# A change to a kernel

A Trainium2 kernel in raw Bass. Each change is traced through the code before it is run; then its result is given, and at the end why.

## The inputs

From the reference program:

~~~python
kernel_name = 'mk_gnn_resnorm_d2_gnn_r8_43d098'
~~~

The reference program's inputs, by name, type and shape:

~~~text
x: float32 [6250, 128]
src: int32 [100000]
dst: int32 [100000]
edge_attr_64: float32 [100000, 64]
edge_weight: float32 [100000]
L0_gnn_Wm: float32 [257, 128]
L0_gnn_bm: float32 [128]
L0_gnn_W1: float32 [256, 128]
L0_gnn_b1: float32 [128]
L0_gnn_W2: float32 [128, 128]
L0_gnn_b2: float32 [128]
L1_gnn_node_att_W: float32 [3, 128, 128]
L1_gnn_rel_att_W: float32 [3, 128, 128]
L1_gnn_rel_att_W1: float32 [3, 64, 128]
L1_gnn_rel_att_b1: float32 [3, 128]
L1_gnn_rel_att_W2: float32 [3, 128]
L1_gnn_rel_att_b2: float32 [3]
L1_gnn_node_fc_W: float32 [128, 128]
L1_gnn_node_fc_b: float32 [128]
L1_gnn_edge_fc_W: float32 [64, 64]
L1_gnn_edge_fc_b: float32 [64]
L1_gnn_out_fc_W: float32 [256, 128]
L1_gnn_out_fc_b: float32 [128]
L1_gnn_gate_W: float32 [128, 1]
L1_gnn_gate_b: float32 [1]
~~~

## The kernel

This version passes the check below. Parts that the changes do not touch are left out, as marked.

~~~python
from collections import namedtuple
from contextlib import ExitStack
import concourse.bass as bass
from concourse import mybir
F32 = mybir.dt.float32
I32 = mybir.dt.int32
BF16 = mybir.dt.bfloat16
F32R = mybir.dt.float32r
ALU = mybir.AluOpType
ACT = mybir.ActivationFunctionType
X = mybir.AxisListType.X
P = 128
# ... lines 13 to 15 left out
W = 32
JC = 8
JP = JC * P
# ... lines 19 to 28 left out
BIG = float(2.0 ** 100)
# ... lines 30 to 45 left out
    def add(self, ins):
        self.n += 1
        ins.then_inc(self.sem, 1)
        return self.n
    def wait(self, n=None):
# ... lines 51 to 70 left out
def tensors(nc, ctx):
# ... lines 72 to 75 left out
    t["ident"], t["shift"] = t["shift_ident"][:, 1:1 + P], t["shift_ident"][:, 0:P]
# ... lines 77 to 84 left out
    t["tile_of_job"] = sb("tile_of_job", [P, JC], I32)
# ... lines 86 to 92 left out
    t["banks"] = ctx.enter_context(nc.psum_tensor("banks", [P, 8, 512], F32))
# ... lines 94 to 97 left out
class Carve:
    def __init__(self, region):
        self.region, self.at = region, 0
    def __call__(self, cols, dt=F32, parts=P):
        words = cols if dt in (F32, I32) else -(-cols // 2)
        ap = self.region[0:parts, self.at:self.at + words]
# ... lines 104 to 106 left out
class RunsInput:
    def __init__(self, nc, ctx, new_sems, t):
# ... lines 109 to 112 left out
        self.ca = ca = region(nc, ctx, "b_region", 8190)
# ... lines 114 to 118 left out
        self.weT, self.w1, self.be = ca(2 * DE, parts=DE), ca(M * P, parts=DE), ca(1, parts=DE)
# ... lines 120 to 125 left out
        self.att, self.rel = ow(M * P), ow(M * P)
# ... lines 127 to 141 left out
    def load_out_weights(self, sp, i):
        for to, src in ((self.att.rearrange("p (m f) -> p m f", m=M), i["attT"].rearrange("m j d -> j m d")),
                        (self.rel.rearrange("p (m f) -> p m f", m=M), i["relT"].rearrange("m j d -> j m d")),
# ... lines 145 to 154 left out
def phase_tables(nc, new_sems, t, i, d, runs, block):
# ... lines 156 to 162 left out
    cb, ca = Carve(planes), Carve(planes)
# ... lines 164 to 176 left out
    tj = ca(JC)
    ws = ca(P)
    turned = [ca(G4) for _ in range(2)]
    bank = t["psum"]
    ident, ones = t["ident"], ca(P)
# ... lines 182 to 184 left out
    def _(pool):
# ... lines 186 to 190 left out
        c.add(nc.gpsimd.affine_select(out=ident[:, :], in_=ident[:, :], compare_op=ALU.not_equal, fill=1.0,
                                      base=0, pattern=[[-1, P]], channel_multiplier=1))
        c.add(nc.gpsimd.affine_select(out=upper, in_=ones, compare_op=ALU.is_gt, fill=0.0,
                                      base=0, pattern=[[1, P]], channel_multiplier=-1))
# ... lines 195 to 240 left out
    def starts_marked(dve, c):
        c.link(nc.vector.tensor_tensor(rec[:, :, ST:ST + P], dI, prevI, ALU.not_equal))
    def tiles_ends(dve, c):
        c.link(nc.vector.scalar_tensor_tensor(real, dd, float(PAD_DST), dd, ALU.is_lt, ALU.mult))
        c.link(nc.vector.reduce_max(km, real, X))
    def windows_counted(dve, c):
# ... lines 247 to 252 left out
        c.add(nc.vector.tensor_tensor_scan(kcum[:, 1:TC], ones[:, 0:TC - 1], km[:, 0:TC - 1], 0.0,
                                           ALU.mult, ALU.add))
# ... lines 255 to 273 left out
    def tiles_of_jobs(dve, c, k):
        c.link(nc.vector.tensor_scalar(cmp, srow, number[:, k:k + 1], 0.0, ALU.is_le, ALU.add,
                                       accum_out=tj[:, k:k + 1]))
        if k == JC - 1:
# ... lines 278 to 297 left out
    def start_rows(pe):
        pe.wait_ge(ch, CH_NIT)
        for k in range(TC):
            last = nc.tensor.matmul(bank[1 + k // 4][:, k % 4 * P:k % 4 * P + P],
                                    rec[:, k, START:START + 1].to_broadcast([P, P]), ident[:, :],
                                    start=True, stop=True)
        last.then_inc(peR, 1)
    def raw_turned(pe, g):
# ... lines 306 to 310 left out
        for j in range(GJ):
            last = nc.tensor.transpose(bank[4 + g % 2][:, j * P:(j + 1) * P], runs.rows[:, g, j, :], ident[:, :])
# ... lines 313 to 350 left out
CH_REC = CH_KM + 3 + 1
CH_NIT = CH_REC + 3
CH_ROWS = CH_NIT + 2
CH_TJ = CH_ROWS + JC + 1
def group_bases(nc, ring, eng_type, q, count=GJ):
    at = q % NG * GJ
    _, v = nc.values_load_multi_w_load_instructions(
        ring[0:1, at:at + count], engines=[eng_type], min_val=0, max_val=N,
        skip_runtime_bounds_check_because="the table's entries are held to at most N when it is made")
    return v
def iterations(eng, t):
    return eng.value_load(t["nit"][0:1, 0:1], min_val=MINIT, max_val=MAXIT)
def iterations_but_one(eng, t):
    return eng.value_load(t["nit"][0:1, 1:2], min_val=MINIT - 1, max_val=MAXIT - 1)
def gather_rows(nc, pool, t, table, idx, rows, idx_ready, rows_used, rows_turned, weights_turned, gathered, after_first,
                products_done, scored, spread):
    def gathers(q, part=range(GJ)):
        hold(pool)
        for j in part:
            s = q * GJ + j
            pool.indirect_dma_start(rows[:, s, :], None, table,
                                    bass.IndirectOffsetOnAxis(idx[:, s:s + 1], 0)).then_inc(gathered[q], 16)
    pool.wait_ge(idx_ready, NG)
    for q in range(NG):
        if q in PRODUCTS_BY:
            pool.wait_ge(products_done, PRODUCTS_BY[q])
        if q in TURNED_BY:
            pool.wait_ge(rows_turned, TURNED_BY[q] + NG)
        gathers(q)
        if q == 0:
            after_first()
    rest = iterations_but_one(pool, t)
    with pool.Fori(0, rest) as it:
        for q in range(NG):
            pool.wait_ge(rows_turned, it * NG + (NG + q - LAG + 1 + NG))
            pool.wait_ge(idx_ready, it * NG + (NG + q + 1))
            pool.wait_ge(rows_used, it * NG + (NG + q + 1))
            gathers(q, range(0, GJ // 2))
            pool.wait_ge(weights_turned, it * NG + (NG + q - LAGW + 1 + NG))
            gathers(q, range(GJ // 2, GJ))
    for q in range(TAIL):
        pool.wait_ge(idx_ready, rest * NG + (NG + q + 1))
        pool.wait_ge(rows_used, rest * NG + (NG + q + 1))
        gathers(q)
RG = 6
LAG = 3
PRODUCTS_BY = {2: 4, 3: 8, 4: 13}
TURNED_BY = {5: 1, 6: 2, 7: 3}
LAGW = 6
ST16 = 16
LASTST = 4
HB = 3
STEPS = 3
LEASH = 4
LOOKS_FROM = 12
NE = 8
NEC = -(-PG // NE)
UNITS = PG // 2
UC = NE // 2
assert PG == 2 * UNITS and NE == 2 * UC
MARK_AT, SEL_AT, COUNT_AT, STEP = 16, 14, 21, 2
SHIFT_AT, HAS_AT = 114, 119
PART_PE, PART_DVE, PART_STEP = 118, 122, 5
CHAIN_AT, PREFIX_AT, NUMBER_AT, START_AT, ROWS_AT, OUT_WEIGHTS_AT, TILES_AT = 3, 8, 9, 10, 11, 12, 12
NC4 = -(-NBLK // 4)
def widths(c):
# ... lines 417 to 423 stand in the diff
    return (t["acc"][:, 2:5, :].rearrange("p a b -> p (a b)")[:, JOB_AT:JOB_AT + JC * TW]
            .rearrange("p (a b) -> p a b", a=JC))
def phase_runs(nc, new_sems, t, i, d, runs, tables, jr, block):
    with ExitStack() as ctx:
        (pre, pre2, ch, ex, flg, hse, tm, ra, dt, gc, ohd, sel, cnt, has, fxi, fxd, enT, enc, enb,
         hr, hrc, gd, h1, h1c, h2, h2d, xbd, owp, owc, ows) = new_sems(*["b_" + n for n in (
                "fold_product", "fold_copied", "chain", "extra_chain", "flag_rows",
                "setup_done", "mlp_product", "relu_done", "dots_done", "gates_copied", "owner_marked",
                "owner_rows", "owner_counted", "counts_shifted", "fix_index", "fix_done",
                "end_turned", "end_scanned", "end_turned_back", "has_rows", "has_copied", "part_done", "hidden",
                "hidden_copied", "hidden_out", "hidden_out_taken", "x_biased", "out_product", "out_copied",
                "out_stored")])
        fg, fsc = new_sems.kept("b_fix_gathered", "b_fix_stored")
        job = jobs_of(t)
        ld, wld, xl, owl, gat = (runs.edges_loaded, runs.weights_loaded, runs.x_loaded, runs.out_weights_loaded, runs.gathered)
        hst = new_sems(*[f"b_runs_stored{s}" for s in range(HB)])
        eld = new_sems("b_even_features_loaded", "b_odd_features_loaded")
        gst = new_sems(*[f"b_gates_stored{s}" for s in range(2)])
        ca, cb, rows, H = runs.ca, runs.cb, runs.rows, runs.H
        other = Carve(t["gate_col"][:, :, :].rearrange("p a b -> p (a b)"))
        stepped = t["psum"][0][:, 0:STEPS * P].rearrange("p (s f) -> p s f", f=P)
        wwp = t["psum"][0][:, STEPS * P:(STEPS + 1) * P]
        rt = [[c(2 * G4) for _ in range(M)] for c in (cb, other)]
        wgt, rst, dF = runs.wgt, runs.rst, ca(EP + 1)
        dI = rst.bitcast(I32)
        ea = cb(2 * UC * G4).rearrange("p (s e) -> p s e", s=2 * UC)
        gout = [cb(G4) for _ in range(2)]
        wf, w2m = ca(M * P), ca(M * W)
        weT, w1, be, b1, w2, wwb, sideI = runs.weT, runs.w1, runs.be, runs.b1, runs.w2, runs.wwb, runs.sideI
        bf = ca(M)
        side = ca(4)
        mine = ca(NBLK), ca(NBLK)
        later = ca(P)
        oh = [ca(P) for _ in range(2)]
        scr = ca(EP)
        cp = ca(2 * NBLK).rearrange("p (a b) -> p a b", a=2)
        cross, pen, single, fix = ca(1), ca(1), ca(1), ca(1)
        fixI = ca(1, I32)
        penrow, crossrow = ca(P), ca(P)
        total, prev = ca(NBLK), ca(NBLK)
        ctot, inn, fixrows, fixed = ca(P), ca(P), ca(P), ca(P)
        wd, w1a, w1b, w2n, bm, hb1, b2r = runs.wd, runs.w1a, runs.w1b, runs.w2n, runs.bm, runs.hb1, runs.b2r
        nhb1 = ca(1)
        hrep, G = cb(G4), cb(G4)
        att, rel, o1, o2, wout = runs.att, runs.rel, runs.o1, runs.o2, runs.wout
        xT = t["hT"]
        negH1 = t["acc"][:, 0, :]
        xb = t["acc"][:, 1, 0:NP].rearrange("p (b f) -> p b f", f=P)
        bank, banks = t["psum"], t["banks"]
        ident = t["ident"]
        two = lambda k, a, z: banks[:, k:k + 2, a:z]
        halves = lambda ap: ap.rearrange("p (h e) -> p h e", h=2)
        LASTR = 2 * EP
        def all_stored(s):
            n = len(range(s, EP // ST16, HB))
            return 16 * (n + LASTST - 1 if (EP // ST16 - 1) % HB == s else n)
        def s_done(k):
            return 2 * k if k else 1
        def r_done(k):
            return 2 * k + 3 if k < EP - 1 else LASTR
        @block.gpsimd
        def _(pool):
            for g in range(RAW, PG):
                if g >= RG:
                    pool.wait_ge(ch, s_done(GJ * (g - RG) + GJ - 1))
                u = g // 2
                for j in range(GJ):
                    if u > LEASH and (g % 2, j) == (0, 0):
                        pool.wait_ge(dt, u - 3 if u >= LOOKS_FROM else u - LEASH)
                    if u >= LOOKS_FROM and (g % 2, j) == (0, 2):
                        pool.wait_ge(tm, M * u - 5)
                    if u >= LOOKS_FROM and (g % 2, j) == (1, 1):
                        pool.wait_ge(tm, M * u - 3)
                    if u >= LOOKS_FROM and (g % 2, j) == (1, 3):
                        pool.wait_ge(dt, u - 2)
                    runs.gather(pool, d["B"], g, j)
            pool.wait_ge(tables.ch, CH_TJ)
            pool.wait_ge(tables.stt, 16)
            pool.wait_ge(tm, M * UNITS)
            def gather_jobs(a, z):
                for k in range(a, z):
                    pool.indirect_dma_start(job[:, k, :], None, d["tiles"],
                                            bass.IndirectOffsetOnAxis(t["tile_of_job"][:, k:k + 1], 0)).then_inc(jr, 16)
            gather_jobs(0, EARLY_JOBS)
            pool.wait_ge(fxi, 1)
            for s in range(HB):
# ... lines 510 to 519 stand in the diff
            for b in range(EP // ST16):
                s = b % HB
                steps = ST16 if b < EP // ST16 - 1 else ST16 // LASTST
                for a in range(0, ST16, steps):
                    sp.wait_ge(ch, r_done(ST16 * b + a + steps - 1))
                    sp.dma_start(d["runs"][0:EC, :].rearrange("(p k) f -> p k f", p=P)
                                 [:, ST16 * b + a:ST16 * b + a + steps, :],
                                 H[:, s * ST16 + a:s * ST16 + a + steps, :]).then_inc(hst[s], 16)
                if b == 2:
                    tables.store_tiles(sp)
                if b == 3:
                    sp.wait_ge(owc, 1)
                    sp.dma_start(d["wout"], wout).then_inc(ows, 16)
                if b == X_AT:
                    sp.wait_ge(runs.tables_stored, 2 * 16)
                    sp.wait_ge(tables.stt, 16)
                    sp.wait_ge(tables.ch, CH_TJ)
                    sp.wait_ge(ows, 16)
                if X_AT <= b < X_AT + NC4:
                    c = b - X_AT
                    z, n = widths(c)
                    sp.dma_start(xb[:, 4 * c:4 * c + z, :].rearrange("p b f -> p (b f)"), i["xrow"][:, c * G4:c * G4 + n]
                                 ).then_inc(xl, 16)
            for s in range(HB):
                sp.wait_ge(hst[s], all_stored(s))
            sp.wait_ge(xl, X_LOADS * 16)
        @block.tensor
        def _(pe):
            tables.b_products(pe)
            pe.wait_ge(wld, 8 * 16)
            nc.tensor.matmul(bank[0][:, 0:M * P], weT, w1, start=True, stop=True)
            for m in range(M):
                last = nc.tensor.matmul(bank[1][:, m:m + 1], w1[:, m * P:(m + 1) * P], be, start=True, stop=True)
            last.then_inc(pre, 1)
            pe.wait_ge(flg, 1)
            nc.tensor.matmul(bank[2][:, 0:P], cross.to_broadcast([P, P]), ident[:, :], start=True, stop=True)
            nc.tensor.matmul(bank[2][:, P:2 * P], pen.to_broadcast([P, P]), ident[:, :], start=True, stop=True
                             ).then_inc(pre, 1)
            tables.raw_turned(pe, 0)
            for g in range(RAW):
                if g + 1 < RAW:
                    tables.raw_turned(pe, g + 1)
                tables.raw_products(pe, g)
            pe.wait_ge(runs.raw_ready, RAW)
            pe.wait_ge(pre2, 1)
            def out_weights():
                pe.wait_ge(owl, 4 * 16)
                pe.wait_ge(tables.ch, CH_ROWS)
                for k in range(M):
                    nc.tensor.matmul(bank[2][:, 0:P], att[:, k * P:(k + 1) * P], o1, start=(k == 0), stop=(k == M - 1))
                for m in range(M):
                    last = nc.tensor.matmul(bank[2][:, (1 + m) * P:(2 + m) * P], rel[:, m * P:(m + 1) * P], o2,
                                            start=True, stop=True)
                last.then_inc(owp, 1)
            def mlp(u):
                pe.wait_ge(eld[u // UC % 2], 16 * (u // UC // 2 + 1))
                for m in range(M):
                    n = M * u + m
                    if n >= 2:
                        pe.wait_ge(ra, n - 1)
                    for h in range(2):
                        last = nc.tensor.matmul(bank[4 + n % 2 * 2 + h][:, :],
                                                wf[h * DE:(h + 1) * DE, m * P:(m + 1) * P],
                                                ea[h * DE:(h + 1) * DE, u % (2 * UC), :], start=True, stop=True)
                    last.then_inc(tm, 1)
            def dots(u):
                pe.wait_ge(ra, 3 * (u + 1))
# ... lines 587 to 609 left out
            def shifted_counts():
# ... lines 611 to 613 left out
                nc.tensor.matmul(bank[1][0:1, 2 * NBLK:4 * NBLK], ident[:, P - 1:P], cp, start=True, stop=True
                                 ).then_inc(has, 1)
            def node_part(c):
# ... lines 617 to 623 left out
                for k in range(z):
                    nc.tensor.matmul(bank[2][:, k * P:(k + 1) * P],
                                     t["has_n"][:, 4 * c + k:4 * c + k + 1].to_broadcast([P, P]), ident[:, :],
# ... lines 627 to 660 left out
            nc.tensor.transpose(bank[0][:, 0:P], H[:, (EP - 1) % (HB * ST16), :], ident[:, :]).then_inc(enT, 1)
            pe.wait_ge(enc, 1)
            nc.tensor.transpose(bank[1][:, 0:P], inn, ident[:, :]).then_inc(enb, 1)
# ... lines 664 to 721 left out
        def _(dve):
# ... lines 723 to 733 left out
            c.add(nc.vector.tensor_tensor(rst[:, 1:EP], dF[:, 1:EP], dF[:, 0:EP - 1], ALU.not_equal))
            c.link(nc.vector.memset(rst[:, 0:1], 1.0))
            c.add(nc.vector.tensor_tensor(pen, cross, single, ALU.mult))
            c.add(nc.vector.tensor_scalar(scr, dF[:, 0:EP], dF[:, 0:1], 0.0, ALU.is_equal, ALU.add, accum_out=fix))
            c.link(nc.vector.tensor_scalar(rst, rst, -BIG, None, ALU.mult))
            nc.vector.scalar_tensor_tensor(fixI, t["iota_c"][:, 0:1], float(EP), fix, ALU.mult, ALU.add
# ... lines 740 to 749 left out
            c.add(nc.vector.tensor_scalar(nhb1, hb1, -1.0, None, ALU.mult))
            c.link(nc.vector.tensor_scalar(total, t["iota_c"][:, :], t["iota_c"][:, 0:1], None, ALU.subtract))
            c.link(nc.vector.memset(side[0:1, 0:1], -1.0))
            for n in range(2):
                c.add(nc.vector.tensor_scalar(mine[n], total, side[:, 2 * n:2 * n + 1], -1.0, ALU.subtract, ALU.mult))
            dve.wait_ge(pre, 2)
            c.add(nc.vector.tensor_scalar(crossrow, bank[2][:, 0:P], 1.0, BIG, ALU.subtract, ALU.mult))
            c.link(nc.vector.tensor_scalar(penrow, bank[2][:, P:2 * P], 1.0, BIG, ALU.subtract, ALU.mult))
            nc.vector.memset(scr[:, 0:1], 0.0).then_inc(pre2, 1)
            def extra(g):
# ... lines 760 to 779 left out
                if TILES_AT <= g < TILES_AT + JC:
# ... lines 781 to 790 left out
            def step(k):
# ... lines 792 to 795 left out
                    dve.wait_ge(gat[s], 64 * (k // (GJ * RG) + 1))
                nc.vector.scalar_tensor_tensor(stepped[:, k % STEPS, :], wwp, wgt[:, k:k + 1], rows[:, s, j, :],
                                               ALU.mult, ALU.add).then_inc(ch, 1)
            def run(k):
                if k % ST16 == 0 and k >= HB * ST16:
                    b = k // ST16
                    dve.wait_ge(hst[b % HB], 16 * (b // HB))
                dve.wait_ge(ch, 2 * k + 1)
                n = HB * ST16
                nc.vector.scalar_tensor_tensor(H[:, k % n, :], H[:, (k - 1) % n, :], rst[:, k:k + 1],
                                               stepped[:, k % STEPS, :], ALU.add, ALU.max).then_inc(ch, 1)
            def mark_owner(b):
                if b >= 2:
                    dve.wait_ge(sel, b - 1)
                c.link(nc.vector.tensor_scalar(later, t["iota_r"][:, :], mine[1][:, b:b + 1], None, ALU.is_lt))
                nc.vector.scalar_tensor_tensor(oh[b % 2], t["iota_r"][:, :], mine[0][:, b:b + 1], later,
                                               ALU.is_ge, ALU.mult).then_inc(ohd, 1)
            def count(b):
                dve.wait_ge(sel, b + 1)
                c.add(nc.vector.tensor_copy(cp[:, 0, b:b + 1], bank[2][:, EP // 2:EP // 2 + 1]))
                nc.vector.tensor_scalar(scr.rearrange("p (h e) -> p h e", h=2), two(1, 0, EP // 2),
                                        t["iota_c"][:, b:b + 1], 0.0, ALU.is_le, ALU.add,
                                        accum_out=cp[:, 1, b:b + 1]).then_inc(cnt, 1)
            def has_edges():
                dve.wait_ge(cnt, NBLK)
                dve.wait_ge(has, 1)
                c.link(nc.vector.scalar_tensor_tensor(total, cp[:, 0, :], float(EP), cp[:, 1, :], ALU.mult, ALU.add))
                turned = bank[1][:, 0:4 * NBLK].rearrange("p (n a b) -> p n a b", n=2, a=2)
                c.link(nc.vector.tensor_copy(cp, turned[:, 0, :, :]))
                c.link(nc.vector.tensor_tensor(cp[0:1, :, 1:NBLK], cp[0:1, :, 1:NBLK], turned[0:1, 1, :, 0:NBLK - 1],
                                               ALU.add))
                c.link(nc.vector.scalar_tensor_tensor(prev, cp[:, 0, :], float(EP), cp[:, 1, :], ALU.mult, ALU.add))
                c.link(nc.vector.tensor_tensor(t["has_n"][:, :], total, prev, ALU.is_gt))
                nc.vector.scalar_tensor_tensor(total, total, -float(1 + EC), t["has_n"][:, :], ALU.add, ALU.mult
                                               ).then_inc(has, 1)
                dve.wait_ge(has, 2)
                c.link(nc.vector.tensor_scalar(t["end_idx"][:, :], total, float(EC), None, ALU.add))
            def part_of_dst(k):
                z, n = widths(k)
                dve.wait_ge(hrc, k + 1)
                if k:
                    dve.wait_ge(h1, k)
                nc.vector.scalar_tensor_tensor(G[:, 0:n], bank[1][:, 0:n], bm, hrep[:, 0:n], ALU.add, ALU.mult
                                               ).then_inc(gd, 1)
            def bias_x(k):
                z, n = widths(k)
                dve.wait_ge(xl, X_LOADS * 16)
                v = xb[:, 4 * k:4 * k + z, :]
                nc.vector.tensor_tensor(v, v, b2r.unsqueeze(1).to_broadcast([P, z, P]), ALU.add).then_inc(xbd, 1)
            def less_hidden(k):
                z, n = widths(k)
                dve.wait_ge(h2, k + 1)
                dve.wait_ge(xbd, k + 1)
                v = xb[:, 4 * k:4 * k + z, :]
                nc.vector.tensor_tensor(v, v, blocks_view(bank[1], 0, z), ALU.subtract).then_inc(h2d, 1)
            step(0)
            for k in range(EP):
                if k + 1 < EP:
                    step(k + 1)
                run(k)
                if k % GJ == GJ - 1:
                    extra(k // GJ)
            dve.wait_ge(enT, 1)
            c.link(nc.vector.tensor_tensor_scan(ctot, penrow, bank[0][:, 0:P], -BIG, ALU.add, ALU.max))
            c.add(nc.vector.memset(inn[:, 0:1], -BIG))
            nc.vector.tensor_tensor(inn[:, 1:P], ctot[:, 0:P - 1], crossrow[:, 1:P], ALU.add).then_inc(enc, 1)
# ... lines 862 to 874 stand in the diff
    return bank[:, 0:(z - a) * P].rearrange("p (b f) -> p b f", f=P)
def phase_nodes0(nc, new_sems, t, i, d, jgs, jr):
    with ExitStack() as ctx:
        (wld, ert, erc, p1, mx, p2, va, ask, root, sh, ln, xt, xtc, hp, hpc, st, ch) = new_sems(*["n_" + n for n in (
# ... lines 879 to 885 stand in the diff
        ca = region(nc, ctx, "n_region", 8190)
        cb = Carve(t["acc"][:, 2:5, :].rearrange("p a b -> p (a b)"))
        w1b, w2 = (ca(P) for _ in range(2))
        fcg = ca(P + 1)
        eps = ca(1)
        fcbr = ca(P)
        cb(JC * M * P)
        jg = gates_by_job(t)
        ends = cb(NBLK * P).rearrange("p (b f) -> p b f", f=P)
        aggT, hid, hrow = ([ca(G4) for _ in range(2)] for _ in range(3))
        v3 = lambda ap: ap.rearrange("p (b f) -> p b f", f=P)
        v, x1 = ([v3(ca(G4)) for _ in range(2)] for _ in range(2))
        stats = [ca(4 * 6).rearrange("p (b s) -> p b s", b=4) for _ in range(2)]
        mv = [ca(4 * 2).rearrange("p (b s) -> p b s", b=4) for _ in range(2)]
# ... lines 900 to 906 stand in the diff
        xb = t["acc"][:, 1, 0:NP].rearrange("p (b f) -> p b f", f=P)
        x1T = t["hT"]
        bank, banks = t["psum"], t["banks"]
        OUT = [bank[3], bank[7]]
        H = banks[:, 5:7, 0:2 * (P + 1)].rearrange("p a (b f) -> p a b f", f=P + 1)
        ident = t["ident"]
        block = ctx.enter_context(nc.Block(no_gpsimd_drain=True))
        rows_of = lambda ap, c, z: ap[c * G4:c * G4 + z * P, :].rearrange("(b p) f -> p b f", p=P)
        @block.sync
        def _(sp):
            for dst, src in ((w1b, i["W1"][D:2 * D, :]), (w2, i["W2"]), (fcg[:, 0:P], i["fc"]), (fcg[:, P:P + 1], i["gw"]),
                             (fcbr, i["fcbv"].partition_broadcast(P))):
                sp.dma_start(dst, src).then_inc(wld, 16)
            sp.wait_ge(jb, JOBS_DONE)
# ... lines 921 to 929 stand in the diff
                sp.dma_start(rows_of(d["h"], c, z), v3(hrow[c % 2])[:, 0:z, :]).then_inc(hst[c % 2], 16)
            def store_x1(c):
                z, n = widths(c)
                sp.wait_ge(ln, c + 1)
                sp.dma_start(d["x1"][c, :, 0:n], x1[c % 2][:, 0:z, :].rearrange("p b f -> p (b f)")).then_inc(x1s[c % 2], 16)
            for c in range(NC4 + 1):
                if c:
                    store_h(c - 1)
                if c < NC4:
                    store_x1(c)
            sp.wait_ge(jst, (GJ + 2) * 16)
            for s in range(2):
                sp.wait_ge(x1s[s], 16 * len(range(s, NC4, 2)))
                sp.wait_ge(hst[s], 16 * len(range(s, NC4, 2)))
        @block.gpsimd
        def _(pool):
            for b in range(NBLK):
                pool.indirect_dma_start(ends[:, b, :], None, d["runs"],
                                        bass.IndirectOffsetOnAxis(t["end_idx"][:, b:b + 1], 0)).then_inc(gat[b // 4], 16)
            for k in range(JC):
                pool.indirect_dma_start(jg[:, k, :, :].rearrange("p m e -> p (m e)"), None, d["gates"][0:TC * P, :],
                                        bass.IndirectOffsetOnAxis(t["tile_of_job"][:, k:k + 1], 0)).then_inc(jgs, 16)
            new_sems.clear_ended()
        @block.tensor
        def _(pe):
            pe.wait_ge(jb, JOBS_BASE)
            nc.tensor.matmul(bank[4][0:JC, 0:P], base, ident[:, :], start=True, stop=True).then_inc(jt, 1)
            for b, field in ((5, job[:, :, SRC:SRC + P]), (3, rel)):
                if b == 3:
                    pe.wait_ge(jb, JOBS_DONE)
                for half in range(2):
                    for k in range(4):
# ... lines 962 to 967 stand in the diff
                pe.wait_ge(gat[c], 16 * z)
                if c >= 2:
                    pe.wait_ge(erc, c - 1)
                for k in range(z):
                    last = nc.tensor.transpose(bank[c % 2][:, k * P:(k + 1) * P], ends[:, 4 * c + k, :], ident[:, :])
                last.then_inc(ert, 1)
            def hidden(c):
                z, n = widths(c)
                pe.wait_ge(erc, c + 1)
                if c:
                    pe.wait_ge(mx, c)
                nc.tensor.matmul(bank[2][:, 0:n], w1b, aggT[c % 2][:, 0:n], start=True, stop=True).then_inc(p1, 1)
            def out(c):
                z, n = widths(c)
                pe.wait_ge(mx, c + 1)
                if c == 0:
                    pe.wait_ge(jrc, 2)
                if c >= 2:
                    pe.wait_ge(va, c - 1)
                for k in range(z):
                    last = nc.tensor.matmul(OUT[c % 2][:, k * P:(k + 1) * P], hid[c % 2][:, k * P:(k + 1) * P], w2,
                                            start=True, stop=True)
                last.then_inc(p2, 1)
            def turn_x1(c):
                z, n = widths(c)
# ... lines 993 to 998 stand in the diff
                    last = nc.tensor.transpose(bank[4][:, k * P:(k + 1) * P], x1[c % 2][:, k, :], ident[:, :])
                last.then_inc(xt, 1)
            def h_rows(c):
                z, n = widths(c)
                pe.wait_ge(xtc, c + 1)
                if c:
                    pe.wait_ge(hpc, c)
                for k in range(z):
                    last = nc.tensor.matmul(H[:, k // 2, k % 2, :], x1T[:, (4 * c + k) * P:(4 * c + k + 1) * P], fcg,
                                            start=True, stop=True)
                last.then_inc(hp, 1)
            for n in range(NC4 + 2):
                if n < NC4:
                    turn_rows(n)
                if 0 <= n - 2:
                    turn_x1(n - 2)
                if n < NC4:
                    hidden(n)
                if 0 <= n - 2:
                    h_rows(n - 2)
                if n < NC4:
                    out(n)
        @block.scalar
        def _(act):
            for half in range(2):
                act.wait_ge(jt, 4 + half)
                nc.scalar.activation(t["rel_col"][:, half * 512:half * 512 + 512], bank[(3, 7)[half]][:, :], ACT.Copy
                                     ).then_inc(jrc, 1)
            act.wait_ge(wld, 5 * 16)
            act.wait_ge(st, 1)
            def copy_rows(c):
                z, n = widths(c)
                act.wait_ge(ert, c + 1)
                if c >= 2:
                    act.wait_ge(p1, c - 1)
                nc.scalar.activation(aggT[c % 2][:, 0:n], bank[c % 2][:, 0:n], ACT.Copy).then_inc(erc, 1)
            def square_root(c):
                z, n = widths(c)
                act.wait_ge(ask, c + 1)
                nc.scalar.activation(std[c % 2][:, 0:z], mv[c % 2][:, 0:z, 1], ACT.Sqrt, bias=eps).then_inc(root, 1)
            def norm(c):
                z, n = widths(c)
                act.wait_ge(sh, c + 1)
                if c >= 2:
                    act.wait_ge(x1s[c % 2], 16 * (c // 2))
                    act.wait_ge(xt, c - 1)
                for k in range(z):
                    last = nc.scalar.activation(x1[c % 2][:, k, :], v[c % 2][:, k, :], ACT.Identity,
                                                bias=nmean[c % 2][:, k:k + 1], scale=std[c % 2][:, k:k + 1])
                last.then_inc(ln, 1)
            def copy_x1(c):
                z, n = widths(c)
                act.wait_ge(xt, c + 1)
                nc.scalar.activation(x1T[:, c * G4:c * G4 + n], bank[4][:, 0:n], ACT.Copy).then_inc(xtc, 1)
            for n in range(NC4 + 2):
                if n < NC4:
                    copy_rows(n)
                if 0 <= n - 2:
                    copy_x1(n - 2)
                if 0 <= n - 1 < NC4:
                    square_root(n - 1)
                    norm(n - 1)
        @block.vector
        def _(dve):
            c_ = Count(dve, ch)
            nc.vector.memset(eps, EPS).then_inc(st, 1)
            nc.vector.memset(t["hT"][:, NP:ACCW], 0.0).then_inc(st, 1)
            b_ = Count(dve, jb)
            dve.wait_ge(jr, 16 * JC)
            b_.link(nc.vector.tensor_tensor(tmp8, jnum, job[:, :, START], ALU.subtract))
            b_.link(nc.vector.scalar_tensor_tensor(base, tmp8, float(W), job[:, :, FIRST], ALU.mult, ALU.add))
            b_.link(nc.vector.tensor_scalar(base, base, float(N), None, ALU.min))
            assert b_.n == JOBS_BASE
            b_.link(nc.vector.tensor_tensor(rel, job[:, :, DST:DST + P],
# ... lines 1073 to 1086 stand in the diff
                dve.wait_ge(p1, c + 1)
                if c >= 2:
                    dve.wait_ge(p2, c - 1)
                nc.vector.tensor_tensor(hid[c % 2][:, 0:n], bank[2][:, 0:n], negH1[:, c * G4:c * G4 + n], ALU.max
                                        ).then_inc(mx, 1)
            def stats_of(c):
                z, n = widths(c)
                dve.wait_ge(p2, c + 1)
                if c >= 2:
                    dve.wait_ge(ln, c - 1)
                nc.vector.tensor_tensor(v[c % 2][:, 0:z, :], blocks_view(OUT[c % 2], 0, z), xb[:, 4 * c:4 * c + z, :],
                                        ALU.add).then_inc(va, 1)
                dve.wait_ge(va, c + 1)
                for k in range(z):
                    c_.add(nc.vector.bn_stats(stats[c % 2][:, k, :], v[c % 2][:, k, :]))
                c_.wait()
                for k in range(z):
                    last = nc.vector.bn_aggr(mv[c % 2][:, k, :], stats[c % 2][:, k, :])
                last.then_inc(ask, 1)
            def shift(c):
                z, n = widths(c)
                dve.wait_ge(root, c + 1)
                c_.link(nc.vector.reciprocal(std[c % 2][:, 0:z], std[c % 2][:, 0:z]))
                nc.vector.scalar_tensor_tensor(nmean[c % 2][:, 0:z], mv[c % 2][:, 0:z, 0], -1.0, std[c % 2][:, 0:z],
                                               ALU.mult, ALU.mult).then_inc(sh, 1)
            def copy_h_rows(c):
                z, n = widths(c)
                dve.wait_ge(hp, c + 1)
                if c >= 2:
                    dve.wait_ge(hst[c % 2], 16 * (c // 2))
                to = hrow[c % 2].rearrange("p (a b f) -> p a b f", a=2, f=P)
                gate = t["gate_n"][:, 4 * c:4 * c + z]
                if z == 4:
                    nc.vector.tensor_copy(gate.rearrange("p (a b) -> p a b", a=2), H[:, :, :, P])
                    last = nc.vector.tensor_tensor(to, H[:, :, :, 0:P],
                                                   fcbr.unsqueeze(1).unsqueeze(1).to_broadcast([P, 2, 2, P]), ALU.add)
                else:
                    nc.vector.tensor_copy(gate, H[:, 0, 0:z, P])
                    last = nc.vector.tensor_tensor(to[:, 0, 0:z, :], H[:, 0, 0:z, 0:P],
                                                   fcbr.unsqueeze(1).to_broadcast([P, z, P]), ALU.add)
                last.then_inc(hpc, 1)
            assert all(widths(c)[0] in (1, 2, 4) for c in range(NC4))
            for n in range(NC4 + 2):
                if 0 <= n - 1 < NC4:
                    stats_of(n - 1)
                if n < NC4:
                    bound_hidden(n)
                if 0 <= n - 1 < NC4:
                    shift(n - 1)
                if 0 <= n - 2:
                    copy_h_rows(n - 2)
JOBS_BASE = 3
JOBS_DONE = 8
def one_hot(nc, t, table, col, out):
    rel = table[:, bass.ds(col, GJ)].unsqueeze(2).to_broadcast([P, GJ, W])
    return nc.vector.tensor_tensor(out, t["iota_w"][:, :].unsqueeze(1).to_broadcast([P, GJ, W]), rel, ALU.is_equal)
def gates_by_job(t):
    return (t["acc"][:, 2:5, :].rearrange("p a b -> p (a b)")[:, 0:JC * M * P]
            .rearrange("p (c m e) -> p c m e", c=JC, m=M))
def phase_edges(nc, new_sems, t, i, d, jgs):
    with ExitStack() as ctx:
        (zero, idxr, gt, tp, hc, wn, sT, pn, mn, sl, lkp, vv, rf, ex, fa, pt, wt, bw, ohs, res, pwl, owl, rpd, hcp, hcc, gsd, ug, ad, sc, ch) = new_sems(
            *["d_" + n for n in (
                "zeroed", "idx_ready", "gates_turned", "rows_turned", "rows_copied", "windows_copied", "scores", "penalty", "lowest",
                "picks", "links_picked", "bounds_spread", "reference", "exp_done", "factor_done", "weights_turned",
                "weights_copied", "gate_weights", "one_hot", "rescaled", "fc_loaded", "out_weights_loaded", "carried_reference", "h_columns", "h_columns_copied", "gates_done", "sums", "windows_added", "scan_chain", "chain")])
# ... lines 1153 to 1156 left out
        ca = region(nc, ctx, "d_region", 9588)
# ... lines 1158 to 1177 left out
        bank, banks = t["psum"], t["banks"]
        TURNED, SCORES, WEIGHTS, BOUNDS = bank[0], bank[1], bank[2], bank[3]
        ident, pick = t["ident"], t["pick"]
# ... lines 1181 to 1210 left out
        def _(sp):
# ... lines 1212 to 1216 left out
            def load_rel(it, h):
                sp.wait_ge(rf, it * NG + (half * (h + 1) - NG + CREDIT))
                hold(sp)
                sp.dma_start(relr[:, half * h:half * (h + 1), :].rearrange("p s e -> p (s e)"),
                             d["rel"][:, bass.ds(it * (NG * P) + half * h * P, half * P)].unsqueeze(1)
# ... lines 1222 to 1247 left out
        def _(pe):
            jg = gates_by_job(t)
            pe.wait_ge(jgs, 16 * JC)
            for s, b in enumerate(GATE_BANKS):
                for k in range(4):
                    last = nc.tensor.transpose(bank[b][:, k * P:(k + 1) * P], jg[:, s % 2 * 4 + k, s // 2, :], ident[:, :])
# ... lines 1254 to 1263 left out
            def turn_rows(it, q):
# ... lines 1265 to 1267 left out
                for j in range(GJ):
                    last = nc.tensor.transpose(TURNED[:, j * P:(j + 1) * P], rows[:, s * GJ + j, :], ident[:, :])
# ... lines 1270 to 1284 left out
            def turn_weights(it, q):
                pe.wait_ge(ex, it * NG + (q + 1 + CREDIT))
                pe.wait_ge(wt, it * NG + (q - 1 + 1 + CREDIT))
                nc.tensor.transpose(WEIGHTS[:, 0:P], PT[q % 2], ident[:, :]).then_inc(pt, 1)
# ... lines 1289 to 1394 left out
        def _(dve):
# ... lines 1396 to 1398 left out
            c.link(nc.vector.memset(vals[1], BIG))
# ... lines 1400 to 1405 left out
            for s in range(2):
                c.add(nc.vector.scalar_tensor_tensor(sel[s][:, 0:8:2], wcol.to_broadcast([P, GJ]), 0.0, blk,
                                                     ALU.is_equal, ALU.mult))
                c.add(nc.vector.memset(sel[s][:, 8:9], 1.0))
            c.link(nc.vector.tensor_scalar(wneg, wcol, -ROOT, None, ALU.mult))
            nc.vector.memset(acc[:, 0:2, :], 0.0).then_inc(zero, 1)
            planes = acc[:, 2:5, :].rearrange("p a b -> p (a b)")
            nc.vector.memset(planes[:, JOB_AT:JOB_AT + JC * TW], 0.0).then_inc(zero, 1)
            dve.wait_ge(gt, 2 * M)
            nc.vector.memset(planes[:, 0:(JC * M + NBLK) * P], 0.0).then_inc(zero, 1)
            dve.wait_ge(zero, 3)
            dve.wait_ge(gsd, 2 * M + 1)
            def lowest(it, q):
# ... lines 1419 to 1424 left out
                nc.vector.tensor_tensor_reduce(low[q % 2], pen[q % 2], SCORES[:, 0:P], 1.0, BIG * 0.5,
                                               ALU.add, ALU.min, vals[q % 2][:, 8:9]).then_inc(mn, 1)
            def picks(it, q):
# ... lines 1428 to 1430 left out
                nc.vector.scalar_tensor_tensor(sel[q % 2][:, 1:9:2], relr[:, s, P - 1:P].to_broadcast([P, GJ]), wcol,
                                               blk, ALU.is_equal, ALU.mult).then_inc(sl, 1)
            def gate_weights(it, q):
# ... lines 1434 to 1438 left out
                nc.vector.tensor_tensor(
                    wts[q % 2][:, :, 1:4, :], oh.unsqueeze(2).to_broadcast([P, GJ, M, W]),
                    t["gate_col"][:, :, bass.ds(col, GJ)].rearrange("p m j -> p j m").unsqueeze(3)
                    .to_broadcast([P, GJ, M, W]), ALU.mult).then_inc(bw, 1)
            PER = 3
            def references(it, q):
# ... lines 1445 to 1450 left out
                cc.add(nc.vector.tensor_scalar(selpen[a], sel[a], -BIG, BIG, ALU.mult, ALU.add))
                cc.link(nc.vector.tensor_tensor_scan(fwd, lnk[a][:, 0:8], BOUNDS[:, 0:8], vals[b][:, 7:8],
                                                     ALU.add, ALU.min))
                cc.link(nc.vector.tensor_tensor_scan(vals[a][:, 0:8][:, ::-1], lnk[a][:, 1:9][:, ::-1],
                                                     fwd[:, ::-1], BIG, ALU.add, ALU.min))
                hold(dve)
                nc.vector.tensor_tensor_reduce(selpen[a], vals[a], selpen[a], 1.0, BIG * 0.5, ALU.add, ALU.min,
# ... lines 1458 to 1493 left out
def phase_nodes1(nc, new_sems, t, i, d, out):
    with ExitStack() as ctx:
# ... lines 1496 to 1501 left out
        ca = region(nc, ctx, "g_region", 7000)
# ... lines 1503 to 1515 left out
        bank = t["psum"]
        ident = t["ident"]
# ... lines 1518 to 1542 left out
        def _(pool):
            pool.wait_ge(cf, 1)
            for n in range(-2, NC4 - 1):
                if n + 1 >= 0:
# ... lines 1547 to 1549 left out
                    nc.gpsimd.tensor_tensor(x1[s][:, 0:z, :], x1[s][:, 0:z, :], col(cx, c, z), ALU.mult).then_inc(xm, 1)
# ... lines 1551 to 1563 left out
        def _(pe):
# ... lines 1565 to 1576 left out
            def turn_sums(to, a, z):
                for b in range(a, z):
                    last = nc.tensor.transpose(to[:, K * b:K * (b + 1)], acc[0:K, 4, b * P:(b + 1) * P], ident[0:K, 0:K])
# ... lines 1580 to 1640 left out
        def _(dve):
# ... lines 1642 to 1648 left out
            c_.link(nc.vector.tensor_tensor(cu, gate, t["has_n"][:, :], ALU.mult))
            c_.add(nc.vector.tensor_tensor(chh, gate, cu, ALU.subtract))
            c_.add(nc.vector.tensor_scalar(cx, gate, -1.0, 2.0, ALU.mult, ALU.add))
# ... lines 1652 to 1658 left out
            def join(c):
                z, n = widths(c)
                dve.wait_ge(bi, c + 1)
                for k in range(1, K):
                    to, before = sA[c % 2], done if k > 1 else None
                    done = []
                    for b in range(z):
                        if before:
                            h_.wait(before[b])
                        last = nc.vector.scalar_tensor_tensor(to[:, b, :], bank_of(c, b, k), rz[:, 4 * c + b, k:k + 1],
                                                              to[:, b, :], ALU.mult, ALU.add)
# ... lines 1670 to 1687 left out
            def shift(c):
# ... lines 1689 to 1691 left out
                nc.vector.scalar_tensor_tensor(nmean[c % 2][:, 0:z], mv[c % 2][:, 0:z, 0], -1.0, std[c % 2][:, 0:z],
                                               ALU.mult, ALU.mult).then_inc(sh, 1)
# ... lines 1694 to 1700 left out
def build(nc, i, out):
    def dram(name, shape, dt=F32):
        return nc.dram_tensor("d_" + name, shape, dt).ap()
    d = dict(tiles=dram("tiles", [TC * P, TW]), B=dram("src_product", [NP, P]),
# ... lines 1705 to 1707 left out
             x1=dram("x1", [NC4, P, G4]), h=dram("h", [NP, P]), rel=dram("rel", [GJ, JP * P // GJ]), link=dram("link", [2 * JP], BF16))
    new_sems = Semaphores(nc)
# ... lines 1710 to 1757 left out
~~~

## The check

Each version is built for the chip and then run in the instruction-level simulator with its race detector on. The run must end, and the outputs must be finite and agree with the reference within bounds. A version can fail by a data race, a semaphore race, a deadlock, NaN or inf, wrong values, a read of memory that it has not written, or a refusal by the build. The simulator fills memory that was never written with NaN and refuses most reads of bytes that still belong to an earlier tile.

## Change 1, to the kernel above

~~~diff
--- before.py
+++ after.py
@@ -417,7 +417,7 @@
     z = min(4, NBLK - 4 * c)
     return z, z * P
 JOB_AT = 12288
-EARLY_JOBS = 5
+EARLY_JOBS = 6
 X_AT = 5
 X_LOADS = 6 + NC4
 def jobs_of(t):
@@ -510,10 +510,11 @@
                 pool.wait_ge(hst[s], all_stored(s))
             pool.indirect_dma_start(fixrows, None, d["runs"],
                                     bass.IndirectOffsetOnAxis(fixI[:, 0:1], 0)).then_inc(fg, 16)
-            gather_jobs(EARLY_JOBS, JC)
+            gather_jobs(EARLY_JOBS, JC - 1)
             pool.wait_ge(fxd, 1)
             pool.indirect_dma_start(d["runs"], bass.IndirectOffsetOnAxis(fixI[:, 0:1], 0), fixed, None
                                     ).then_inc(fsc, 16)
+            gather_jobs(JC - 1, JC)
             pool.wait_ge(fsc, 16)
         @block.sync
         def _(sp):
@@ -862,13 +863,13 @@
             planes = t["acc"][:, 2:5, :].rearrange("p a b -> p (a b)")
             dve.wait_ge(dt, UNITS)
             nc.vector.memset(planes[:, (JC * M + NBLK) * P:JOB_AT], 0.0)
-            dve.wait_ge(fg, 16)
-            dve.wait_ge(enb, 1)
-            nc.vector.tensor_tensor(fixed, fixrows, bank[1][:, 0:P], ALU.max).then_inc(fxd, 1)
             dve.wait_ge(tm, M * UNITS)
             for s in range(2):
                 dve.wait_ge(gst[s], 32 * (UNITS // 2))
             nc.vector.memset(planes[:, JOB_AT + JC * TW:3 * ACCW], 0.0)
+            dve.wait_ge(fg, 16)
+            dve.wait_ge(enb, 1)
+            nc.vector.tensor_tensor(fixed, fixrows, bank[1][:, 0:P], ALU.max).then_inc(fxd, 1)
 def hold(eng):
     eng.nop(nofuse=True)
 def blocks_view(bank, a, z):
@@ -879,7 +880,8 @@
                 "weights_loaded", "rows_turned", "rows_copied", "hidden_product", "hidden_bounded", "out_product",
                 "x_added", "root_asked", "root_done", "shift_done", "normed", "x1_turned", "x1_copied", "h_rows",
                 "h_rows_copied", "eps", "chain")])
-        jb, jt, jcp, jrc, jst = new_sems("n_jobs", "n_jobs_turned", "n_jobs_copied", "n_rel_copied", "n_jobs_stored")
+        jb, jt, jcp, jrc, jst, jlk = new_sems("n_jobs", "n_jobs_turned", "n_jobs_copied", "n_rel_copied", "n_jobs_stored",
+                                              "n_links_copied")
         x1s = new_sems("n_x1_even_stored", "n_x1_odd_stored")
         hst = new_sems("n_h_even_stored", "n_h_odd_stored")
         gat = new_sems.kept(*[f"n_rows_gathered{c}" for c in range(NC4)])
@@ -900,7 +902,8 @@
         std, nmean = ([ca(4) for _ in range(2)] for _ in range(2))
         job, jnum = jobs_of(t), t["iota_c"][:, 0:JC]
         rel = ca(JP).rearrange("p (a b) -> p a b", a=JC)
-        linked, linkt = ca(JC), ca(2 * JC, BF16).rearrange("p (a b) -> p a b", a=JC)
+        linked, marks = ca(JC), ca(2 * JC).rearrange("p (e c) -> p e c", e=2)
+        linkt = ca(2 * P, BF16, parts=JC)
         base, tmp8 = ca(JC), ca(JC)
         baseI = ca(P, I32, parts=JC)
         negH1 = t["acc"][:, 0, :]
@@ -921,9 +924,10 @@
             for j in range(GJ):
                 sp.dma_start(d["rel"][j, :].rearrange("(c q e) -> q c e", c=JC, e=P), rel[j:P:GJ, :, :]
                              ).then_inc(jst, 16)
-            sp.dma_start(d["link"].rearrange("(c p e) -> p c e", p=P, e=2), linkt).then_inc(jst, 16)
             sp.wait_ge(jcp, 1)
             sp.dma_start(d["base"].rearrange("(c p) -> c p", p=P), baseI).then_inc(jst, 16)
+            sp.wait_ge(jlk, 1)
+            sp.dma_start(d["link"].rearrange("(c n) -> c n", c=JC), linkt).then_inc(jst, 16)
             def store_h(c):
                 z, n = widths(c)
                 sp.wait_ge(hpc, c + 1)
@@ -962,6 +966,11 @@
                         last = nc.tensor.matmul(bank[(b, b + 1 if b == 5 else 7)[half]][:, k * P:(k + 1) * P],
                                                 field[:, half * 4 + k, :], ident[:, :], start=True, stop=True)
                     last.then_inc(jt, 1)
+            pe.wait_ge(jcp, 1)
+            for e in range(2):
+                last = nc.tensor.matmul(bank[4][0:JC, (1 + e) * P:(2 + e) * P], marks[:, e, :], ident[:, :],
+                                        start=True, stop=True)
+            last.then_inc(jt, 1)
             pe.wait_ge(wld, 5 * 16)
             def turn_rows(c):
                 z, n = widths(c)
@@ -993,6 +1002,7 @@
                 pe.wait_ge(ln, c + 1)
                 if c == 0:
                     pe.wait_ge(jcp, 3)
+                    pe.wait_ge(jlk, 1)
                 if c:
                     pe.wait_ge(xtc, c)
                 for k in range(z):
@@ -1073,14 +1083,18 @@
                                             base.unsqueeze(2).to_broadcast([P, JC, P]), ALU.subtract))
             b_.link(nc.vector.tensor_tensor(linked, jnum, job[:, :, START], ALU.is_equal))
             b_.link(nc.vector.scalar_tensor_tensor(linked, job[:, :, ST], 1.0, linked, ALU.subtract, ALU.mult))
-            b_.add(nc.vector.tensor_scalar(linkt[:, :, 0], linked, 1.0, BIG, ALU.add, ALU.mult))
-            b_.add(nc.vector.tensor_scalar(linkt[:, :, 1], rel[:, :, P - 1], 0.0, BIG, ALU.not_equal, ALU.mult))
+            b_.add(nc.vector.tensor_single_scalar(marks[:, 0, :], linked, 1.0, ALU.add))
+            b_.add(nc.vector.tensor_single_scalar(marks[:, 1, :], rel[:, :, P - 1], 0.0, ALU.not_equal))
             assert b_.n == JOBS_DONE
             dve.wait_ge(jt, 1)
             nc.vector.tensor_copy(baseI, bank[4][0:JC, 0:P]).then_inc(jcp, 1)
             for half in range(2):
                 dve.wait_ge(jt, 2 + half)
                 nc.vector.tensor_copy(t["src_col"][:, half * 512:half * 512 + 512], bank[5 + half][:, :]).then_inc(jcp, 1)
+            dve.wait_ge(jt, 6)
+            nc.vector.tensor_scalar(linkt.rearrange("c (p e) -> c p e", e=2),
+                                    bank[4][0:JC, P:3 * P].rearrange("c (e p) -> c p e", e=2), BIG, None, ALU.mult
+                                    ).then_inc(jlk, 1)
             dve.wait_ge(wld, 5 * 16)
             def bound_hidden(c):
                 z, n = widths(c)
~~~

### Trace

1. The hunks, in order.
- `EARLY_JOBS` goes from 5 to 6; it splits the `job` gathers counted on `jr`.
- Pool in `phase_runs`: job 7's gather moves behind the `fixed` scatter (`jr`, `fxd`, `fsc`).
- Vector in `phase_runs`: the `fixed` max, with its waits on `fg` and `enb`, moves behind the last `planes` memset.
- New semaphore `jlk`.
- `marks` is fp32 [128, 2, 8]; `linkt` becomes bf16 [8, 256].
- Sync: the `d["link"]` store moves behind `jlk` and is viewed as `(c n)`.
- Tensor: two matmuls into `bank[4][0:8, 128:384]` behind `jcp >= 1`; a sixth `jt` increment.
- `turn_x1(0)` gains `wait_ge(jlk, 1)`.
- Vector: two `tensor_single_scalar` write `marks`; a `tensor_scalar` reads `bank[4]` into `linkt` behind `jt >= 6`.

2. Gather counts. Before: jobs 0..4, then 5..7. After: 0..5, then 6, then 7. Each adds 16 to `jr`, total 128, and the reader waits `dve.wait_ge(jr, 16 * JC)` = 128. The full count still means all eight rows have landed.

3. Does job 5, now early, overwrite bytes still in use? `job` is `acc[:, 2:5]` flattened, from column `JOB_AT` = 12288; job 5 covers 12288 + 5·TW to 12288 + 6·TW. `cb = Carve(planes)` appears in `phase_tables`, and `phase_runs` takes `cb = runs.cb`, `rows`, `H`; where these lie is left out, as is TW. The old place of job 5 followed `fxi >= 1`, all `hst` stores and the issue of the `fixrows` gather. After the loop of row gathers, the new place follows only `tables.ch >= CH_TJ`, `tables.stt >= 16` and `tm >= M * UNITS`.

4. The `cb` carves printed, in order: `rt[0]` (M × 2·G4), `ea` (2·UC·G4), `gout` (2 × G4), `hrep`, `G` (G4 each). G4 = 4·P = 512 follows from `bank[1][:, 0:n]` with n = z·P; M = 3 follows from `ra, 3 * (u + 1)`; UC = 4. Sizes: 3072, 4096, 1024, 512, 512, total 9216 words beyond an unprinted start. The memset of `planes[:, JOB_AT + JC * TW:]` waits on `tm` and `gst`, which suggests `cb` reaches into the job region or past it. If `gout` lay under job 5, the early gather would race its last users, which `tm` does not cover. If job 5 lies under `ea`, the wait on `tm >= M * UNITS` covers it. The start offset is left out, so this stays open; the printed lines show no overlap.

5. Job 7 moved later. It now follows `fxd >= 1` and every earlier wait, so it gains order. The block ends on `fsc >= 16` without waiting for job 7; `jr` is passed into `phase_nodes0` and waited there at 128 before any read of `job`.

6. The vector reorder: can it deadlock? `fxd` now needs `dt >= UNITS`, `tm >= M * UNITS`, `gst[s]`, `fg`, `enb`. `tm` comes from `mlp` on the tensor engine; `fg` comes from the pool before its `fxd` wait. The only printed waiter on `fxd` is the pool's scatter, followed by `fsc` and job 7. The `gst` stores are not printed; they store `gout`, which does not use `fixed`. No cycle shows. The read of `bank[1][:, 0:P]` stays behind `enb >= 1`, which the transpose itself increments. The memset before it writes `planes`, disjoint from `fixed` and `fixrows` in `ca`.

7. Who writes `marks` before the matmul? The `jb` count: 1, 2, 3 (`JOBS_BASE`), `rel` 4, `linked` 5 and 6, `marks` 7 and 8 = `JOBS_DONE`. `link` waits after its increment, so `linked` and `rel` are complete before the `marks` writes. The tensor engine passes `pe.wait_ge(jb, JOBS_DONE)` at `b == 3`, ahead of the new matmuls, so both halves are written.

8. Bank 4 order. The Trainium skill, "PSUM — Partial Sum Buffer", states that two engines in one bank and quadrant collide even at disjoint columns. Partitions 0..7 are all in quadrant 0.
- Tensor writes [0:8, 0:128], `jt` = 1.
- Vector copies `baseI` after `jt >= 1`, `jcp` = 1.
- Tensor waits `jcp >= 1`, then writes columns 128:256 and 256:384; `jt` = 6.
- Vector reads 128:384 after `jt >= 6`, `jlk` = 1.
- `turn_x1(0)` writes bank 4 after `jlk >= 1`.
Each hand-over has its own wait. The same page says `first_mm` clears bits, not data, so the second matmul with `start=True` leaves the first's columns readable.

9. The `jt` values. Increments: base 1, banks 5 and 6 give 2 and 3, banks 3 and 7 give 4 and 5, `marks` gives 6. All come from matmuls, which that page states complete in program order, so 6 covers both `e` matmuls. The scalar waits at 4 and 5 keep their meaning. `jcp` increments come from three vector copies; the wait at 1 precedes nothing else that could meet it, since the `baseI` copy is first on a FIFO queue, and `sp.wait_ge(jcp, 1)` already stands on it.

10. Cycles. Tensor's `jcp >= 1` needs `jt >= 1`, already given. Vector's `jt >= 6` needs `jcp >= 1` and `jb >= 8`, both issued earlier on vector. Sync's `jlk` wait precedes `store_x1`; `jlk` needs nothing from sync after `wld`. `jst` still receives GJ + 2 = 6 DMAs, matching `(GJ + 2) * 16`.

11. Operands. `marks[:, e, :]` is [128, 8] contiguous fp32, the same form as `base`; with `ident` moving, the output is [8, 128]: out[c, p] = marks[p, e, c]. The values are 0, 1 or `linked + 1`, small integers, exact. The new `tensor_scalar` has one PSUM input starting at partition 0 and an SBUF bf16 output with element stride 2; dim 0 carries the partitions on both sides. BIG = 2^100 fits bf16 exactly, and 0·BIG = 0.

12. Layout. Old: `link[c·256 + p·2 + e]` = value(p, c, e). New: `linkt[c, p·2 + e]` = bank[c, 128 + e·128 + p]·BIG, stored at c·256 + p·2 + e. For c = 7, p = 127, e = 1 both give 2047, the last of 2·JP = 2048. The DMA is bf16 to bf16, no cast.

13. Space in `n_region` (8190 words). P-sized: 128 + 128 + 129 + 1 + 128 = 514; `aggT`, `hid`, `hrow` 3072; `v`, `x1` 2048; `stats` 48, `mv` 16, `std`/`nmean` 16; `rel` 1024; `linked` 8, `marks` 16, `linkt` 128; `base`, `tmp8` 16; `baseI` 128. Total 7034 words = 28136 bytes against 32760 bytes; it fits with 4624 bytes spare.

14. Weighing. The `phase_nodes0` rework closes at every access; its riskiest new one, the vector read of bank 4, is closed by `dve.wait_ge(jt, 6)` before and `pe.wait_ge(jlk, 1)` after. The riskiest access overall is job 5's early write into `planes`, guarded by `pool.wait_ge(tm, M * UNITS)`; an overlap with another live carve would be a data race, but its offsets are left out. On the printed lines the version is expected to pass.

Verdict before the run: it passes the check (chance of passing: 66 in 100).

### Result

The version passed the check. It also gave the right result on a Trainium2 chip.

## Why change 1 passed

A near version failed with a data race:

~~~text
PsumBankConflict: PSUM bank conflict (core 0): PE WRITE(banks) and the earlier DVE READ(banks) both use PSUM bank 4, partitions 0-31, and nothing orders them: the earlier instruction is DVE instruction #1884 and engine PE is only synchronized with DVE instructions through #1883.
Prior Instruction I-10982 : DVE TensorCopy wait:S[n_jobs_turned]>=1 out=[dt.int32@n_region_set+6906:[[8190, 8], [1, 128]]] in=[dt.float32@banks_set+2048:[[4096, 8], [1, 128]]]  update:S[n_jobs_copied]++1
[cut]
~~~

From that version to this one:

~~~diff
--- before.py
+++ after.py
@@ -967,4 +967,5 @@
                                                 field[:, half * 4 + k, :], ident[:, :], start=True, stop=True)
                     last.then_inc(jt, 1)
+            pe.wait_ge(jcp, 1)
             for e in range(2):
                 last = nc.tensor.matmul(bank[4][0:JC, (1 + e) * P:(2 + e) * P], marks[:, e, :], ident[:, :],
~~~

The place most exposed was PSUM bank 4 in `phase_nodes0`. The two new matmuls write `bank[4][0:JC, (1 + e) * P:(2 + e) * P]`, columns 128 to 384, while `nc.vector.tensor_copy(baseI, bank[4][0:JC, 0:P])` reads columns 0 to 128 on the same partitions.

The rule comes from the Trainium skill, "PSUM — Partial Sum Buffer": two engines in one bank and 32-partition quadrant at once collide, even at disjoint columns. The message agrees: it names bank 4, partitions 0-31.

The line that keeps it right is `pe.wait_ge(jcp, 1)`. The `baseI` copy itself gives the first `jcp` increment, so the matmuls start only after that read ends.

The near version lacks exactly this line. Its prior instruction I-10982 is that copy: it waits on `n_jobs_turned >= 1`, writes int32 [8, 128], reads `banks_set+2048` (4 × 512, bank 4) and increments `n_jobs_copied`. The last vector wait before it on the tensor engine is then `pe.wait_ge(jb, JOBS_DONE)`, met by the second `marks` write, likely #1883, one before the copy at #1884. The PE write is cut from the message; it is likely the `e = 0` matmul.

In the earlier kernel the next printed write to bank 4, in `turn_x1(0)`, stood behind `pe.wait_ge(jcp, 3)`.

The trace in hindsight. Step 8 decided it: it listed each hand-over of bank 4 and found `pe.wait_ge(jcp, 1)` between the `baseI` copy and the new matmuls.

Step 11 is false in "an SBUF bf16 output with element stride 2": `linkt.rearrange("c (p e) -> c p e", e=2)` is written contiguously, with innermost step 1, and it is the PSUM input, viewed `"c (e p) -> c p e"`, whose innermost step is 128 elements. This does not touch the verdict. The recounts of steps 2, 4, 7, 9, 12 and 13 hold (128, 9216, 8, 6, 2047, 7034). 

Steps 3, 4 and 6 rested on left-out lines; step 13 used the G4 inferred in step 4 and left the unprinted `region` unit assumed. The pass settles job 5's early gather: no race reported. It also settles the reorder in step 6: no deadlock.

To carry over. When a change adds a matmul into unused columns of a PSUM bank that another engine reads on the same 32-partition quadrant, find the semaphore wait that puts it after that read. Disjoint columns do not separate the two, and an earlier wait on the same engine covers only the instructions up to its increment.
